# A change to a kernel

A Trainium2 kernel in Tile for eight cores. Each change is traced through the code before it is run; then its result is given, and at the end why.

## The inputs

From the reference program:

~~~python
kernel_name = 'mk_perceiver_d1_seqx_r2_b2b66c'
~~~

The reference program's inputs, by name, type and shape, before any split over the cores:

~~~text
x: bfloat16 [1, 256, 512]
ctx_1024: bfloat16 [1, 25088, 512]
L0_xattn_Wq: bfloat16 [512, 512]
L0_xattn_Wk: bfloat16 [512, 512]
L0_xattn_Wv: bfloat16 [512, 512]
L0_xattn_Wo: bfloat16 [512, 512]
L0_attn_Wqk: bfloat16 [512, 1024]
L0_attn_bqk: bfloat16 [1024]
L0_attn_Wv: bfloat16 [512, 512]
L0_attn_bv: bfloat16 [512]
L0_attn_Wn: bfloat16 [512, 16]
L0_attn_bn: bfloat16 [16]
L0_attn_Wo: bfloat16 [512, 512]
L0_attn_bo: bfloat16 [512]
L0_ffn_w1_w: bfloat16 [2048, 512]
L0_ffn_w1_s: bfloat16 [2048]
L0_ffn_w2_w: bfloat16 [2048, 512]
L0_ffn_w2_s: bfloat16 [2048]
L0_ffn_h1_w: bfloat16 [2048, 2048]
L0_ffn_h1_s: bfloat16 [2048]
L0_ffn_h2_w: bfloat16 [2048, 2048]
L0_ffn_h2_s: bfloat16 [2048]
L0_ffn_w3_w: bfloat16 [512, 2048]
L0_ffn_w3_s: bfloat16 [512]
~~~

## The kernel

This version passes the check below. Lines that stand in the diff are not repeated here, as marked.

~~~python
from contextlib import ExitStack
import numpy as np
import ml_dtypes
from concourse import mybir
import concourse.bass as bass
BF = mybir.dt.bfloat16
F32 = mybir.dt.float32
AF = mybir.ActivationFunctionType
ALU = mybir.AluOpType
ET = mybir.EngineType
ALL = [list(range(8))]
A2A = dict(rearrange="R p S f -> S p R f")
AG = dict(repeat="R p f -> S p R f")
AGC = dict(repeat="R p c t -> S p c R t")
C8 = ("core_a", "core_b", "hbm")
def input_shard_spec():
    return {
        "ctx_1024": (None, C8, None),
        "L0_attn_Wv": (None, C8),
        "L0_attn_bv": (C8,),
        "L0_attn_Wn": (None, C8),
        "L0_attn_bn": (C8,),
        "L0_ffn_w1_w": (C8, None),
        "L0_ffn_w1_s": (C8,),
        "L0_ffn_w2_w": (C8, None),
        "L0_ffn_w2_s": (C8,),
        "L0_ffn_h1_w": (C8, None),
        "L0_ffn_h1_s": (C8,),
        "L0_ffn_h2_w": (C8, None),
        "L0_ffn_h2_s": (C8,),
        "L0_ffn_w3_w": (C8, None),
# ... lines 32 to 38 stand in the diff
    for sg in range(2):
        b = 25 * sg
        for j in range(8):
            for gi in range(2):
                c = {0: 1, 1: 1, 7: 0.5}.get(j, 2)
                due = b - 1.2 if j == 0 else (b + 1.2 if j == 1 else b + 4 * (j - 1) - 0.6)
                if j == 7:
# ... lines 46 to 56 stand in the diff
    pro = [t[2] for t in pend if t[0] < -0.5]
    pend = [t for t in pend if t[0] >= -0.5]
    per = 10.0
    cyc = []
    credit = 8.0
    cur = None
    for n in range(NCYC):
        credit += per
        todo = []
        while True:
            if cur is None:
                for t in pend:
                    if t[1] <= n:
                        cur = [t, 0]
                        pend.remove(t)
                        break
                if cur is None:
                    break
            t, i = cur
            if credit < t[3][i] * 0.5 and t[0] >= n + 1:
                break
            credit -= t[3][i]
            todo.append((t[2], i))
            cur = [t, i + 1] if i + 1 < len(t[3]) else None
        credit = min(credit, 10.0)
        cyc.append(todo)
    tail = []
    if cur:
        tail += [(cur[0][2], i) for i in range(cur[1], len(cur[0][3]))]
    for t in pend:
        tail += [(t[2], i) for i in range(len(t[3]))]
    return pro, cyc, tail
def kernel(tc, ins, outs):
    nc = tc.nc
    with ExitStack() as st, tc.manual_schedule(engines={ET.PE, ET.DVE, ET.Activation, ET.Pool, ET.SP}):
        body(tc, nc, ins, outs, st)
def body(tc, nc, ins, outs, st):
    PS = bass.MemoryType.PSUM
    W = st.enter_context(tc.tile_pool(name="w", bufs=1))
    kvp = st.enter_context(tc.tile_pool(name="kvp", bufs=8))
    small = st.enter_context(tc.tile_pool(name="small", bufs=2))
    spool = st.enter_context(tc.tile_pool(name="sp", bufs=9))
    pm = st.enter_context(tc.tile_pool(name="pm", bufs=2, space=PS))
    st_ps = ExitStack()
    ps = st_ps.enter_context(tc.tile_pool(name="ps", bufs=3, space=PS))
    ident_np = np.eye(128, dtype=np.float32)
    ident_d = nc.inline_tensor(ident_np.astype(ml_dtypes.bfloat16))
    i128 = np.arange(128)
    mask_d = nc.inline_tensor((i128[:, None] <= i128[None, :]).astype(ml_dtypes.bfloat16))
    sel_np = np.zeros((8, 128, 4, 64), dtype=np.float32)
    for r in range(8):
        for f in range(64):
            d = 64 * r + f
            sel_np[r, d % 128, d // 128, f] = 1.0
# ... lines 111 to 117 stand in the diff
    nc.scalar.dma_start(out=ident[:], in_=ident_d[:, :])
    WkT = [W.tile([128, 4, 256], BF, name=f"WkT{h}") for h in range(2)]
    WqT = [W.tile([128, 4, 256], BF, name=f"WqT{h}") for h in range(2)]
    WvT = [W.tile([128, 4, 256], BF, name=f"WvT{h}") for h in range(2)]
    WoT = W.tile([128, 4, 512], BF, name="WoT")
    ctx = ins["ctx_1024"]
    chunk0 = [0, 256, 512, 1024, 1536, 2048, 2560, 3072]
    ntok = [256, 256, 512, 512, 512, 512, 512, 64]
    ctxT = [W.tile([128, 4, ntok[j]], BF, name=f"ctxT{j}") for j in range(8)]
    def loc(t):
        if t < 4:
            return t // 2, (t % 2) * 128
        return 1 + t // 4, (t % 4) * 128
    def tdma(out, in_):
        nc.sync.dma_start(out=out, in_=in_, transpose=True)
    def wload(wt, nm, h):
# ... lines 134 to 142 stand in the diff
    cload(3)
    wload(WkT, "Wk", 1)
    wload(WqT, "Wq", 1)
    wload(WvT, "Wv", 1)
    for j in range(4, 8):
        cload(j)
    tdma(WoT[:], ins["L0_xattn_Wo"][:, :])
    w1T = W.tile([128, 4, 256], BF, name="w1T")
    w2T = W.tile([128, 4, 256], BF, name="w2T")
    h1T = W.tile([128, 16, 256], BF, name="h1T")
    h2T = W.tile([128, 16, 256], BF, name="h2T")
    w3T = W.tile([128, 16, 64], BF, name="w3T")
    tdma(w1T[:], ins["L0_ffn_w1_w"][:, :])
    tdma(w2T[:], ins["L0_ffn_w2_w"][:, :])
    tdma(h1T[:], ins["L0_ffn_h1_w"][:, :])
    tdma(h2T[:], ins["L0_ffn_h2_w"][:, :])
    tdma(w3T[:], ins["L0_ffn_w3_w"][:, :])
    eps = 1e-5
    def layernorm(out, x, P):
        bs = small.tile([128, 6], F32, name="bs")
        ag = small.tile([128, 2], F32, name="ag")
        rs = small.tile([128, 1], F32, name="rs")
        nc.vector.bn_stats(bs[0:P, :], x)
        nc.vector.bn_aggr(ag[0:P, :], bs[0:P, :])
        nc.vector.tensor_scalar(out=ag[0:P, 1:2], in0=ag[0:P, 1:2], scalar1=eps, scalar2=None, op0=ALU.add)
        nc.gpsimd.tensor_tensor(out=rs[0:P, :], in0=ag[0:P, 1:2], in1=mhalf[0:P, :], op=ALU.pow)
        nc.vector.tensor_scalar(out=out, in0=x, scalar1=ag[0:P, 0:1], scalar2=rs[0:P, :], op0=ALU.subtract, op1=ALU.mult)
    wup = W.tile([128, 256], BF, name="wup")
    nc.vector.memset(wup[:], 0.0)
    wps = ps.tile([128, 2, 512], F32, name="wps", tag="s")
    for i in range(18):
        nc.tensor.matmul(wps[:, 0, 0:256], lhsT=wup[:, 0:128], rhs=wup[:], start=True, stop=True)
    hxT = W.tile([128, 4, 256], BF, name="hxT")
    bs = W.tile([128, 2, 6], F32, name="xbs")
    mv = W.tile([128, 2, 2], F32, name="xmv")
    rs = W.tile([128, 2], F32, name="xrs")
    for t in range(2):
        nc.vector.bn_stats(bs[:, t, :], xx[:, t, :])
# ... lines 181 to 194 stand in the diff
    VS = {}
    acc = [W.tile([128, 2, 256], F32, name=f"acc{sg}") for sg in range(2)]
    S = {}
    def do_q(gp):
        for g2 in range(2):
# ... lines 200 to 206 stand in the diff
        qp = live["t"]
        for q in range(4):
            f = (g % 2) * 128 + 32 * q
            nc.tensor.matmul(qp[32 * q:32 * q + 32, :], lhsT=WqT[g // 2][:, c, f:f + 32], rhs=hxT[:, c, :],
                             start=c == 0, stop=c == 3, tile_position=(0, 32 * q), skip_group_check=True)
        if c == 3:
            nc.vector.tensor_copy(qT[:, g, :], qp[:])
    live = {}
    def do_K(sg, gi, j, c):
        n = ntok[j]
        if c == 0:
            live["t"] = pm.tile([128, 512], F32, name="kp", tag="m")
        kp = live["t"]
        for q in range(4):
            nc.tensor.matmul(kp[32 * q:32 * q + 32, 0:n], lhsT=WkT[sg][:, c, gi * 128 + 32 * q:gi * 128 + 32 * q + 32],
                             rhs=ctxT[j][:, c, :], start=c == 0, stop=c == 3, tile_position=(0, 32 * q), skip_group_check=True)
# ... lines 223 to 229 stand in the diff
        if i == 0:
            live["t"] = pm.tile([128, 2, 256], F32, name="vp", tag="m")
        vp = live["t"]
        t2, c = i // 4, i % 4
        j, o = loc(2 * tp + t2)
        for q in range(lo // 32, hi // 32):
            nc.tensor.matmul(vp[32 * q:32 * q + 32, t2, :], lhsT=ctxT[j][:, c, o + 32 * q - lo:o + 32 * q - lo + 32],
                             rhs=WvT[sg][:, c, :], start=c == 0, stop=c == 3,
                             tile_position=(0, 32 * q), skip_group_check=True)
        if i == 4 * nt - 1:
            vt = kvp.tile([128, 2, 256], BF, name="vt", bufs=9)
            VS[sg, tp] = vt
            nc.vector.tensor_copy(vt[lo:hi, 0:nt, :], vp[lo:hi, 0:nt, :])
    def do_AV(sg, qd, k):
        ts = QUADS[sg][qd]
        nt = len(ts)
        if k == 0:
            live["t"] = pm.tile([128, 2, 256], F32, name="ap", tag="m")
        ap = live["t"]
        g2, t2 = k // nt, k % nt
        t = ts[t2]
        lo, hi = (0, 128) if t < 24 else (64 * sg, 64 * sg + 64)
        for i in range(4):
            f = g2 * 128 + 32 * i
            nc.tensor.matmul(ap[32 * i:32 * i + 32, g2, :], lhsT=VS[sg, t // 2][lo:hi, t % 2, f:f + 32],
                             rhs=S[sg, t][lo:hi, i, g2, :], start=t2 == 0, stop=t2 == nt - 1,
                             tile_position=(lo, 32 * i), skip_group_check=True)
# ... lines 257 to 264 stand in the diff
                                        in0=acc[sg][:].rearrange("p g (s t) -> p g s t", s=8),
                                        in1=ap[:].rearrange("p g (s t) -> p g s t", s=8), op=ALU.add)
# ... lines 267 to 272 stand in the diff
        s = spool.tile([128, 4, 2, 256], BF, name="S")
        if t < 24:
            parts = [(sg, 0, 128)]
        else:
            parts = [(0, 0, 64), (1, 64, 64)]
        for u, lo, P in parts:
            S[u, t] = s
        for g2 in range(2):
            for i in range(4):
                for u, lo, P in parts:
                    nc.tensor.matmul(pr[i // 2][lo:lo + P, i % 2, g2 * 256:g2 * 256 + 256],
                                     lhsT=KT[u, g2, j][32 * i:32 * i + 32, o:o + P],
                                     rhs=qT[32 * i:32 * i + 32, 2 * u + g2, :], start=True, stop=True,
                                     tile_position=(32 * i, lo), skip_group_check=True)
        for p in range(2):
# ... lines 288 to 294 stand in the diff
    def o_exchange(sg):
        if sg == 0:
            with tc.collective(replica_groups=ALL, shared_outs=[orecv[0][:]], sems=1) as cc:
                exchange(cc, 0, orecv[0][:].rearrange("p r g t -> p r (g t)"), osend[0][:].rearrange("p r g t -> p r (g t)"), A2A, orecv[0][:])
    def exchange(cc, k, out, inp, pat, whole):
# ... lines 300 to 305 stand in the diff
    nc.sync.dma_start(out=mask[:], in_=mask_d[:, :])
    Wqk = ins["L0_attn_Wqk"]
    aWqk = W.tile([128, 4, 128], BF, name="aWqk")
    bqk = W.tile([128, 1], BF, name="bqk")
    aWo = W.tile([64, 8, 512], BF, name="aWo")
    aWv = W.tile([128, 4, 64], BF, name="aWv")
    abv = W.tile([1, 64], BF, name="abv")
    aWn = W.tile([128, 4, 2], BF, name="aWn")
    abn = W.tile([1, 2], BF, name="abn")
    abo = W.tile([1, 512], BF, name="abo")
    scb = W.tile([128, 8], BF, name="scb")
    s3b = W.tile([128, 64], BF, name="s3b")
    xo = W.tile([32, 512], BF, name="xo")
    sel = W.tile([128, 4, 64], BF, name="sel")
    pid = nc.sync.partition_id()
    for i in range(2):
        nc.sync.dma_start(out=aWqk[:, :, 64 * i:64 * i + 64], in_=Wqk[:, bass.ds(pid * 64 + 512 * i, 64)].rearrange("(c p) f -> p c f", p=128))
        nc.sync.dma_start(out=bqk[64 * i:64 * i + 64, :], in_=ins["L0_attn_bqk"][bass.ds(pid * 64 + 512 * i, 64)].rearrange("(p o) -> p o", o=1))
    nc.sync.dma_start(out=aWv[:], in_=ins["L0_attn_Wv"][:, :].rearrange("(c p) f -> p c f", p=128))
    nc.sync.dma_start(out=abv[:], in_=ins["L0_attn_bv"][:].rearrange("(o f) -> o f", o=1))
    nc.sync.dma_start(out=aWn[:], in_=ins["L0_attn_Wn"][:, :].rearrange("(c p) f -> p c f", p=128))
    nc.sync.dma_start(out=abn[:], in_=ins["L0_attn_bn"][:].rearrange("(o f) -> o f", o=1))
    nc.sync.dma_start(out=aWo[:], in_=ins["L0_attn_Wo"][:, :].rearrange("(c p) f -> p c f", p=64))
    nc.sync.dma_start(out=abo[:], in_=ins["L0_attn_bo"][:].rearrange("(o f) -> o f", o=1))
    for i, k in enumerate(["w1_s", "w2_s", "h1_s", "h2_s"]):
        nc.sync.dma_start(out=scb[:, 2 * i:2 * i + 2], in_=ins["L0_ffn_" + k][:].rearrange("(m p) -> p m", p=128))
    nc.sync.dma_start(out=s3b[:], in_=ins["L0_ffn_w3_s"][:].partition_broadcast(128))
    nc.sync.dma_start(out=xo[:], in_=ins["x"][0, bass.ds(pid * 32, 32), :])
    nc.sync.dma_start(out=sel[:], in_=sel_d[bass.ds(pid * 128, 128), :, :])
    sc32 = W.tile([128, 8], F32, name="sc32")
    b32 = W.tile([128, 1], F32, name="b32")
    ones = W.tile([1, 256], BF, name="ones")
    onesF = W.tile([128, 128], BF, name="onesF")
    epsT = W.tile([128, 1], F32, name="epsT")
# ... lines 340 to 345 stand in the diff
        nc.vector.memset(ones[:], 1.0)
        nc.vector.memset(onesF[:], 1.0 / 512.0)
        nc.vector.memset(epsT[:], 1e-5)
        nc.vector.memset(zer[:], 0.0)
        for h in range(2):
            nc.vector.tensor_copy(Wnr[:, :, 32 * h:32 * h + 32], aWn[:, :, h:h + 1].to_broadcast([128, 4, 32]))
# ... lines 352 to 372 stand in the diff
    tc, nc, W, pm, ins, outs, st = (env[k] for k in ("tc", "nc", "W", "pm", "ins", "outs", "st"))
    pt = st.enter_context(tc.tile_pool(name="pt", bufs=5, space=bass.MemoryType.PSUM, reuse_waits="tile"))
    def bank(shape, nm):
# ... lines 376 to 381 stand in the diff
    eps = 1e-5
    TT, CP, STT = nc.vector.tensor_tensor, nc.vector.tensor_copy, nc.vector.scalar_tensor_tensor
    mm = nc.tensor.matmul
    aT = W.tile([128, 4, 8, 32], BF, name="aT")
# ... lines 386 to 450 stand in the diff
            mm(qps[0:64, :], lhsT=aWqk[:, c, 0:64], rhs=aT[:, c, :, :], start=c == 0, stop=c == 3, tile_position=(0, 0), skip_group_check=True)
            mm(kps[64:128, :], lhsT=aWqk[:, c, 64:128], rhs=aT[:, c, :, :], start=c == 0, stop=c == 3, tile_position=(0, 64), skip_group_check=True)
        akT = W.tile([64, 256], BF, name="akT")
# ... lines 454 to 464 stand in the diff
            for h in range(2):
                dst = (spd[h][:, 0, :], spo[h][:], spd[h][:, 1, :])[blk]
                kl = 128 if blk == 2 else 0
# ... lines 468 to 487 stand in the diff
            for h in range(2):
                mm(cp[32 * h:32 * h + 32, 0:128] if j == 0 else cp[32 * h:32 * h + 32, 128:256],
                   lhsT=av[:, sl, 32 * h:32 * h + 32], rhs=sb(h),
                   start=j < 2, stop=j != 1, skip_group_check=True, tile_position=(0, 32 * h))
# ... lines 492 to 554 stand in the diff
~~~

## The check

Each version is built for the chip and then run in the instruction-level simulator with its race detector on. The run must end, and the outputs must be finite and agree with the reference within bounds. A version can fail by a data race, a semaphore race, a deadlock, NaN or inf, wrong values, a read of memory that it has not written, or a refusal by the build. The simulator fills memory that was never written with NaN and refuses most reads of bytes that still belong to an earlier tile. Tile gives a tile its slot at its first write; tiles of one tag take their slots in the order in which the code first writes them, while other ready work may be reordered; a deadlock over slots is found when the kernel is built. The race detector takes semaphore waits and drains, with what follows from them, as order. Queue order serves between TensorE's matmuls and transposes, except in the row-tile case below; on another engine it does not order a compute instruction's write after an earlier compute instruction's read, whatever the distance. It also counts as data races, when nothing orders them, two engines on one PSUM bank and 32-partition quadrant, reads included; two matmuls from different row tiles of one tiling mode into one bank and quadrant; and two Pool instructions in which different Q7 cores both read or both write the same 16 partitions, the cores being counted from each operand's start partition. A wait on an engine's compute instruction covers its earlier compute instructions. Most reads of SBUF or PSUM bytes last written under another tensor's name are refused, padding included.

## Change 1, to the kernel above

~~~diff
--- before.py
+++ after.py
@@ -32,7 +32,7 @@
         "L0_ffn_w3_s": (C8,),
     }
 QUADS = [[(0, 1, 2, 3), (4, 5, 6, 7), (8, 9, 10, 11), (12, 13, 14, 15), (16, 17, 18, 19), (20, 21, 22, 23, 24)],
-         [(0, 1, 2, 3, 24), (4, 5, 6, 7), (8, 9, 10, 11), (12, 13, 14, 15), (16, 17, 18, 19), (20, 21, 22), (23,)]]
+         [(0, 1, 2, 3, 24), (4, 5, 6, 7), (8, 9, 10, 11), (12, 13, 14, 15), (16, 17, 18, 19), ]]
 NCYC = 49
 def plan():
     pend = []
@@ -46,11 +46,12 @@
                     due = 22.6
                 pend.append((due + 0.1 * gi, -99, ("K", sg, gi, j), [c] * 4))
         for tp in range(13):
-            pend.append((b + 4 * (tp // 2) + 4.4 if tp < 12 else 26.5, -99, ("V", sg, tp), [1] * (8 if tp < 12 else 4)))
+            pend.append((min(b + 4 * (tp // 2) + 4.4, 47.0) if tp < 12 else 26.5, -99, ("V", sg, tp), [1] * (8 if tp < 12 else 4)))
         for qd, ts in enumerate(QUADS[sg]):
             hi = max(t for t in ts if t < 24 or sg == 0) + 1
-            rel = b + hi + (0 if (sg, qd) == (1, 5) else 1)
-            pend.append((b + hi + 2.6, rel, ("AV", sg, qd), [1] * (2 * len(ts))))
+            pend.append((b + hi + 2.6, b + hi + 1, ("AV", sg, qd), [1] * (2 * len(ts))))
+    pend.append((48.5, 47, ("INJ",), [1] * 4))
+    pend.append((48.6, 48, ("AVF",), [1] * 6))
     for g in (2, 3):
         pend.append((20.0 + 0.1 * g, -99, ("Q", g), [1] * 4))
     pend.sort(key=lambda t: (t[0], t[2]))
@@ -111,7 +112,7 @@
     sel_d = nc.inline_tensor(sel_np.reshape(1024, 4, 64).astype(ml_dtypes.bfloat16))
     mhalf = W.tile([128, 1], F32, name="mhalf")
     nc.gpsimd.memset(mhalf[:], -0.5)
-    xx = W.tile([128, 2, 512], BF, name="xx")
+    xx = W.tile([128, 2, 512], BF, name="xx", tag="xx")
     for t in range(2):
         nc.sync.dma_start(out=xx[:, t, :], in_=ins["x"][0, t * 128:(t + 1) * 128, :])
     ident = W.tile([128, 128], BF, name="ident")
@@ -134,9 +135,9 @@
         tdma(wt[h][:], ins["L0_xattn_" + nm][256 * h:256 * h + 256, :])
     def cload(j):
         tdma(ctxT[j][:], ctx[0, chunk0[j]:chunk0[j] + ntok[j], :])
-    wload(WqT, "Wq", 0)
     wload(WkT, "Wk", 0)
     cload(0)
+    wload(WqT, "Wq", 0)
     cload(1)
     wload(WvT, "Wv", 0)
     cload(2)
@@ -181,14 +182,16 @@
         nc.vector.bn_aggr(mv[:, t, :], bs[:, t, :])
     nc.vector.tensor_scalar(out=rs[:], in0=mv[:, :, 1], scalar1=eps, scalar2=None, op0=ALU.add)
     nc.gpsimd.tensor_tensor(out=rs[:], in0=rs[:], in1=mhalf[:].to_broadcast([128, 2]), op=ALU.pow)
-    hx = W.tile([128, 2, 512], BF, name="hx")
+    hx = W.tile([128, 2, 512], BF, name="hx", tag="hx")
     for t in range(2):
         nc.vector.tensor_scalar(out=hx[:, t, :], in0=xx[:, t, :], scalar1=mv[:, t, 0:1], scalar2=rs[:, t:t + 1], op0=ALU.subtract, op1=ALU.mult)
-    def hx_T():
-        for t in range(2):
-            tp = pm.tile([128, 4, 128], BF, name="tp", tag="m")
-            for c in range(4):
-                nc.tensor.transpose(tp[:, c, :], hx[:, t, c * 128:(c + 1) * 128], ident[:])
+    def hx_T(t):
+        tp = pm.tile([128, 4, 128], BF, name="tp", tag="m")
+        for c in range(4):
+            nc.tensor.transpose(tp[:, c, :], hx[:, t, c * 128:(c + 1) * 128], ident[:])
+        if t:
+            nc.scalar.activation(hxT[:, :, t * 128:(t + 1) * 128], tp[:], AF.Identity)
+        else:
             nc.vector.tensor_copy(hxT[:, :, t * 128:(t + 1) * 128], tp[:])
     qT = W.tile([128, 4, 256], BF, name="qT")
     KT = {}
@@ -200,7 +203,10 @@
             qp = pm.tile([128, 256], F32, name="qp", tag="m")
             for c in range(4):
                 nc.tensor.matmul(qp[:], lhsT=WqT[gp][:, c, g2 * 128:(g2 + 1) * 128], rhs=hxT[:, c, :], start=c == 0, stop=c == 3)
-            nc.vector.tensor_copy(qT[:, 2 * gp + g2, :], qp[:])
+            if g2:
+                nc.scalar.activation(qT[:, 2 * gp + g2, :], qp[:], AF.Identity)
+            else:
+                nc.vector.tensor_copy(qT[:, 2 * gp + g2, :], qp[:])
     def do_Q(g, c):
         if c == 0:
             live["t"] = pm.tile([128, 256], F32, name="qp", tag="m")
@@ -223,7 +229,10 @@
         if c == 3:
             kt = kvp.tile([128, 512], BF, name="kt", bufs=8)
             KT[sg, gi, j] = kt
-            nc.vector.tensor_copy(kt[:, 0:n], kp[:, 0:n])
+            if sg == 0 and j == 0:
+                nc.scalar.activation(kt[:, 0:n], kp[:, 0:n], AF.Identity)
+            else:
+                nc.vector.tensor_copy(kt[:, 0:n], kp[:, 0:n])
     def do_V(sg, tp, i):
         nt = 2 if tp < 12 else 1
         lo, hi = (0, 128) if tp < 12 else (64 * sg, 64 * sg + 64)
@@ -257,8 +266,8 @@
         if k == 2 * nt - 1:
             if qd == 0:
                 nc.vector.tensor_copy(acc[sg][:], ap[:])
-            elif qd == len(QUADS[sg]) - 1:
-                if sg == 0:
+            elif sg == 0 and qd == len(QUADS[sg]) - 1:
+                if True:
                     for wt in (WoT, w1T, w2T, h1T, h2T, w3T):
                         nc.vector.tensor_copy(osend[0][:, 0, 0, 0:1], wt[:, 0, 0:1])
                 nc.vector.tensor_tensor(out=osend[sg][:].rearrange("p s g t -> p g s t"),
@@ -267,6 +276,33 @@
                 o_exchange(sg)
             else:
                 nc.vector.tensor_tensor(out=acc[sg][:], in0=acc[sg][:], in1=ap[:], op=ALU.add)
+    fin = []
+    aa = W.tile([128, 2, 2, 256], BF, name="aa", tag="xx")
+    ahi, alo = aa[:, 0], aa[:, 1]
+    def do_INJ(k):
+        if k == 0:
+            nc.vector.tensor_copy(ahi, acc[1][:])
+            nc.vector.tensor_tensor(out=alo, in0=acc[1][:], in1=ahi, op=ALU.subtract)
+            fin.extend(pm.tile([128, 256], F32, name="fin", tag="m") for _ in range(2))
+        for i in range(4):
+            nc.tensor.matmul(fin[k % 2][32 * i:32 * i + 32, :], lhsT=ident[:, 32 * i:32 * i + 32],
+                             rhs=(ahi, alo)[k // 2][:, k % 2, :], start=k < 2, stop=False,
+                             tile_position=(0, 32 * i), skip_group_check=True)
+    def do_AVF(k):
+        t, g2 = 20 + k // 2, k % 2
+        for i in range(4):
+            f = g2 * 128 + 32 * i
+            nc.tensor.matmul(fin[g2][32 * i:32 * i + 32, :], lhsT=VS[1, t // 2][:, t % 2, f:f + 32],
+                             rhs=S[1, t][:, i, g2, :], start=False, stop=t == 23,
+                             tile_position=(0, 32 * i), skip_group_check=True)
+    def o_final():
+        for g2 in range(2):
+            o = osend[1][:, :, g2, :]
+            i = fin[g2][:].rearrange("p (s t) -> p s t", s=8)
+            if g2:
+                nc.scalar.activation(o, i, AF.Identity)
+            else:
+                nc.vector.tensor_copy(o, i)
     def do_scores(sg, t):
         j, o = loc(t)
         pr = [ps.tile([128, 2, 512], F32, name="sc", tag="s") for _ in range(2)]
@@ -288,7 +324,7 @@
             nc.scalar.activation(s[:, 2 * p:2 * p + 2, :, :], pr[p][:].rearrange("p i (g q) -> p i g q", g=2),
                                  AF.Sigmoid, scale=float(32 ** -0.5))
     def run(task, i):
-        {"K": do_K, "V": do_V, "AV": do_AV, "Q": do_Q}[task[0]](*task[1:], i)
+        {"K": do_K, "V": do_V, "AV": do_AV, "Q": do_Q, "INJ": do_INJ, "AVF": do_AVF}[task[0]](*task[1:], i)
     osend = [W.tile([128, 8, 2, 32], BF, name=f"osend{sg}") for sg in range(2)]
     orecv = [W.tile([128, 8, 2, 32], BF, name=f"orecv{sg}") for sg in range(2)]
     oT = [W.tile([128, 2, 32], BF, name=f"oT{sg}") for sg in range(2)]
@@ -300,6 +336,11 @@
         inc = cc.remote_dma_broadcast_einops(out, inp, remote_sem=cc.sems[k], **pat)
         cc.wait_inc(cc.sems[k], inc, acquire=[whole])
     def o_reduce(sg):
+        if sg == 1:
+            with nc.allow_low_precision("bf16 sum result"):
+                for g2 in range(2):
+                    nc.vector.tensor_reduce(out=oT[sg][:, g2, :], in_=orecv[sg][:, :, g2, :].rearrange("p r t -> p t r"), axis=mybir.AxisListType.X, op=ALU.add)
+            return
         with nc.allow_low_precision("bf16 sum result"):
             nc.vector.tensor_reduce(out=oT[sg][:], in_=orecv[sg][:].rearrange("p r g t -> p g t r"), axis=mybir.AxisListType.X, op=ALU.add)
     mask = W.tile([128, 128], BF, name="mask")
@@ -340,6 +381,33 @@
     zer = W.tile([128, 128], BF, name="zer")
     Wnr = W.tile([128, 4, 64], BF, name="Wnr")
     bnr = W.tile([1, 64], BF, name="bnr")
+    WoC = W.tile([128, 4, 512], BF, name="WoC")
+    aWoC = W.tile([64, 8, 512], BF, name="aWoC")
+    aboC = W.tile([1, 512], BF, name="aboC")
+    xoh = W.tile([32, 512], BF, name="xoh")
+    xol = W.tile([32, 512], BF, name="xol")
+    xof = W.tile([32, 512], F32, name="xof", tag="hx")
+    wm = W.tile([128, 16], F32, name="wm")
+    def centre(step):
+        if step < 4:
+            nc.vector.tensor_reduce(out=wm[:, step:step + 1], in_=WoT[:, step, :], axis=mybir.AxisListType.X, op=ALU.add)
+            nc.vector.tensor_scalar(out=wm[:, step:step + 1], in0=wm[:, step:step + 1], scalar1=1.0 / 512.0, scalar2=None, op0=ALU.mult)
+            nc.gpsimd.tensor_scalar(out=WoC[:, step, :], in0=WoT[:, step, :], scalar1=wm[:, step:step + 1], scalar2=None, op0=ALU.subtract)
+        elif step < 12:
+            k = step - 4
+            nc.vector.tensor_reduce(out=wm[0:64, step:step + 1], in_=aWo[:, k, :], axis=mybir.AxisListType.X, op=ALU.add)
+            nc.vector.tensor_scalar(out=wm[0:64, step:step + 1], in0=wm[0:64, step:step + 1], scalar1=1.0 / 512.0, scalar2=None, op0=ALU.mult)
+            nc.gpsimd.tensor_scalar(out=aWoC[:, k, :], in0=aWo[:, k, :], scalar1=wm[0:64, step:step + 1], scalar2=None, op0=ALU.subtract)
+        elif step == 12:
+            nc.vector.tensor_reduce(out=wm[0:1, 12:13], in_=abo[:], axis=mybir.AxisListType.X, op=ALU.add)
+            nc.vector.tensor_scalar(out=wm[0:1, 12:13], in0=wm[0:1, 12:13], scalar1=1.0 / 512.0, scalar2=None, op0=ALU.mult)
+            nc.gpsimd.tensor_scalar(out=aboC[:], in0=abo[:], scalar1=wm[0:1, 12:13], scalar2=None, op0=ALU.subtract)
+        else:
+            nc.vector.tensor_reduce(out=wm[0:32, 13:14], in_=xo[:], axis=mybir.AxisListType.X, op=ALU.add)
+            nc.vector.tensor_scalar(out=wm[0:32, 13:14], in0=wm[0:32, 13:14], scalar1=1.0 / 512.0, scalar2=None, op0=ALU.mult)
+            nc.gpsimd.tensor_scalar(out=xof[:], in0=xo[:], scalar1=wm[0:32, 13:14], scalar2=None, op0=ALU.subtract)
+            nc.gpsimd.tensor_copy(xoh[:], xof[:])
+            nc.gpsimd.tensor_tensor(out=xol[:], in0=xof[:], in1=xoh[:], op=ALU.subtract)
     def tail_consts():
         nc.vector.tensor_copy(sc32[:], scb[:])
         nc.vector.tensor_copy(b32[:], bqk[:])
@@ -352,21 +420,29 @@
             nc.vector.tensor_copy(bnr[:, 32 * h:32 * h + 32], abn[:, h:h + 1].to_broadcast([1, 32]))
         nc.vector.tensor_tensor(out=w3T[:], in0=w3T[:], in1=s3b[:].rearrange("p (o f) -> p o f", o=1).to_broadcast([128, 16, 64]), op=ALU.mult)
     pro, cyc, tail = plan()
-    hx_T()
-    for t in pro:
-        for i in range(4):
-            run(t, i)
+    assert pro == [("K", 0, 0, 0), ("K", 0, 1, 0)], pro
+    for i in range(4):
+        run(pro[0], i)
+    hx_T(0)
+    hx_T(1)
+    for i in range(4):
+        run(pro[1], i)
     do_q(0)
     for n in range(NCYC):
         do_scores(n // 25, n % 25)
         for t, i in cyc[n]:
             run(t, i)
-        if n == 30:
+        if n == 29:
             tail_consts()
+        if 30 <= n < 44:
+            centre(n - 30)
         if n == 38:
             o_reduce(0)
     for t, i in tail:
         run(t, i)
+    do_AVF(6)
+    do_AVF(7)
+    o_final()
     st_ps.close()
     tail_body(locals())
 def tail_body(env):
@@ -376,6 +452,7 @@
         return pt.tile(shape, F32, name=nm, tag="t")
     osend, orecv, oT, o_reduce, exchange = (env[k] for k in ("osend", "orecv", "oT", "o_reduce", "exchange"))
     WoT, w1T, w2T, h1T, h2T, w3T = (env[k] for k in ("WoT", "w1T", "w2T", "h1T", "h2T", "w3T"))
+    WoC, aWoC, aboC, xoh, xol = (env[k] for k in ("WoC", "aWoC", "aboC", "xoh", "xol"))
     aWqk, aWv, abv, abo, aWo, Wnr, bnr, ones, onesF, zer, sc32, b32, xo, sel, mask, ident, epsT, wup = (
         env[k] for k in ("aWqk", "aWv", "abv", "abo", "aWo", "Wnr", "bnr", "ones", "onesF", "zer", "sc32", "b32", "xo",
                          "sel", "mask", "ident", "epsT", "wup"))
@@ -386,65 +463,75 @@
     fT = W.tile([128, 4, 8, 32], BF, name="fT")
     rT = W.tile([128, 4, 8, 32], BF, name="rT")
     crecv = W.tile([64, 8, 32], BF, name="crecv")
-    hall = [[W.tile([128, 8, 2, 128], BF, name=f"hall{l}{h}") for h in range(2)] for l in range(3)]
+    hall = [[[W.tile([128, 8, 128], BF, name=f"hall{l}{h}{m}") for m in range(2)] for h in range(2)] for l in range(3)]
     yall = [W.tile([128, 8, 64], BF, name=f"yall{h}") for h in range(2)]
     dps = pt.tile([128, 512], F32, name="dps", tag="d", bufs=1)
     def warm(k):
         for _ in range(k):
             mm(dps[:, 0:128], lhsT=wup[:, 0:128], rhs=wup[:, 0:128], start=True, stop=True)
-    shared = [orecv[1], aT, crecv, fT, rT] + [t for l in hall for t in l] + yall
+    shared = [orecv[1], aT, crecv, fT, rT] + [t for l in hall for h in l for t in h] + yall
     with tc.collective(replica_groups=ALL, shared_outs=[t[:] for t in shared], sems=len(shared)) as cc:
         sem = {id(t): k for k, t in enumerate(shared)}
         def xch(whole, out, inp, pat):
             exchange(cc, sem[id(whole)], out, inp, pat, whole[:])
         xch(orecv[1], orecv[1][:].rearrange("p r g t -> p r (g t)"), osend[1][:].rearrange("p r g t -> p r (g t)"), A2A)
-        x1p = pm.tile([128, 4, 32], F32, name="x1p", tag="m")
-        mm(x1p[:].rearrange("p d t -> p (d t)"), lhsT=zer[:], rhs=zer[:], start=True, stop=False, skip_group_check=True)
+        def zeroed(nm):
+            p = bank([128, 4, 32], nm)
+            mm(p[:].rearrange("p d t -> p (d t)"), lhsT=zer[:], rhs=zer[:], start=True, stop=False, skip_group_check=True)
+            return p
+        def add(p, d, w, r, last=False):
+            mm(p[:, d, :], lhsT=w[..., d * 128:(d + 1) * 128], rhs=r, start=False, stop=last, skip_group_check=True)
+        x1p = zeroed("x1p")
         for d in range(4):
-            mm(x1p[:, d, :], lhsT=xo[:, d * 128:(d + 1) * 128], rhs=ident[0:32, 0:32], start=False, stop=False, skip_group_check=True)
+            add(x1p, d, xoh, ident[0:32, 0:32])
+            add(x1p, d, xol, ident[0:32, 0:32])
             for k in range(2):
-                mm(x1p[:, d, :], lhsT=WoT[:, k, d * 128:(d + 1) * 128], rhs=oT[0][:, k, :], start=False, stop=False, skip_group_check=True)
+                add(x1p, d, WoC[:, k, :], oT[0][:, k, :])
         warm(20)
         o_reduce(1)
-        for d in range(4):
-            for k in range(2):
-                mm(x1p[:, d, :], lhsT=WoT[:, 2 + k, d * 128:(d + 1) * 128], rhs=oT[1][:, k, :], start=False, stop=k == 1, skip_group_check=True)
+        for k in range(2):
+            for d in range(4):
+                add(x1p, d, WoC[:, 2 + k, :], oT[1][:, k, :], k == 1)
         junk = W.tile([128, 1], F32, name="junk")
         def prefetch(func):
             nc.scalar.activation(junk[:], epsT[:], func)
         def ln_T(src, nm, extra=None):
-            x = W.tile([128, 4, 32], F32, name="x" + nm)
-            xb = W.tile([128, 4, 32], BF, name="xb" + nm)
-            if extra is None:
-                CP(xb[:], src)
-                CP(x[:], src)
-            else:
-                TT(out=xb[:], in0=src, in1=extra, op=ALU.add)
-                TT(out=x[:], in0=src, in1=extra, op=ALU.add)
-            xc = W.tile([128, 4, 32], F32, name="xc" + nm)
             sq = W.tile([128, 4, 32], BF, name="sq" + nm)
             hs = W.tile([128, 4, 32], BF, name="hs" + nm)
             sd = W.tile([128, 32], F32, name="sd" + nm)
-            mp = bank([128, 32], "mp")
-            warm(3)
-            for c in range(4):
-                mm(mp[:], lhsT=onesF[:], rhs=xb[:, c, :], start=c == 0, stop=c == 3)
-            warm(6)
-            b = lambda ap: ap.rearrange("p (o t) -> p o t", o=1).to_broadcast([128, 4, 32])
-            TT(out=xc[:], in0=x[:], in1=b(mp[:]), op=ALU.subtract)
-            TT(out=sq[:], in0=xc[:], in1=xc[:], op=ALU.mult)
+            if extra is None:
+                xc = src
+                nc.scalar.activation(sq[:], xc, AF.Square)
+            else:
+                x = W.tile([128, 4, 32], F32, name="x" + nm)
+                xc = x[:]
+                TT(out=xc, in0=src, in1=extra, op=ALU.add)
+                TT(out=sq[:], in0=xc, in1=xc, op=ALU.mult)
             vp = bank([128, 32], "vp")
+            warm(4)
             for c in range(4):
                 mm(vp[:], lhsT=onesF[:], rhs=sq[:, c, :], start=c == 0, stop=c == 3)
             nc.scalar.activation(sd[:], vp[:], AF.Sqrt, bias=epsT[:])
             nc.vector.reciprocal(sd[:], sd[:])
-            TT(out=hs[:], in0=xc[:], in1=b(sd[:]), op=ALU.mult)
-            return x, xb, hs
+            b = lambda ap: ap.rearrange("p (o t) -> p o t", o=1).to_broadcast([128, 4, 32])
+            TT(out=hs[:], in0=xc, in1=b(sd[:]), op=ALU.mult)
+            return hs
         prefetch(AF.Sqrt)
-        x1, x1b, hs1 = ln_T(x1p[:], "a")
+        hs1 = ln_T(x1p[:], "a")
+        x1c = W.tile([128, 4, 32], F32, name="x1c")
+        CP(x1c[:], x1p[:])
         prefetch(AF.Exp)
         xch(aT, aT[:], hs1[:], AGC)
-        warm(26)
+        xfp = bank([128, 4, 32], "xfp")
+        mm(xfp[:].rearrange("p d t -> p (d t)"), lhsT=zer[:], rhs=zer[:], start=True, stop=False, skip_group_check=True)
+        for d in range(4):
+            add(xfp, d, xo, ident[0:32, 0:32])
+            add(xfp, d, abo, ones[:, 0:32])
+            for k in range(4):
+                add(xfp, d, WoT[:, k, :], oT[k // 2][:, k % 2, :], k == 3)
+        xf = W.tile([128, 4, 32], F32, name="xf")
+        CP(xf[:], xfp[:])
+        warm(16)
         qps = bank([128, 256], "qps")
         kps = bank([128, 256], "kps")
         for c in range(4):
@@ -454,11 +541,10 @@
         aqT = W.tile([64, 256], BF, name="aqT")
         nc.vector.tensor_scalar(out=aqT[:], in0=qps[0:64, :], scalar1=b32[0:64, :], scalar2=None, op0=ALU.add)
         nc.scalar.activation(akT[:], kps[64:128, :], AF.Identity, bias=b32[64:128, :])
-        vps = pm.tile([128, 2, 64], F32, name="vps", tag="m")
-        for s in range(2):
-            for c in range(4):
-                mm(vps[:, s, :], lhsT=aT[:, c, 4 * s:4 * s + 4, :].rearrange("p r t -> p (r t)"), rhs=aWv[:, c, :], start=c == 0, stop=False)
-            mm(vps[:, s, :], lhsT=ones[:, 0:128], rhs=abv[:], start=False, stop=True)
+        np_ = pm.tile([64, 256], F32, name="np_", tag="m")
+        for c in range(4):
+            mm(np_[:], lhsT=Wnr[:, c, :], rhs=aT[:, c, :, :], start=c == 0, stop=False)
+        mm(np_[:], lhsT=bnr[:], rhs=ones[:], start=False, stop=True)
         spd = [bank([128, 2, 128], f"spd{h}") for h in range(2)]
         spo = [bank([128, 128], f"spo{h}") for h in range(2)]
         for blk in range(3):
@@ -468,20 +554,21 @@
                 ql = 0 if blk == 0 else 128
                 mm(dst, lhsT=akT[32 * h:32 * h + 32, kl:kl + 128], rhs=aqT[32 * h:32 * h + 32, ql:ql + 128],
                    start=True, stop=True, skip_group_check=True, tile_position=(32 * h, 0))
-        np_ = pm.tile([64, 256], F32, name="np_", tag="m")
-        for c in range(4):
-            mm(np_[:], lhsT=Wnr[:, c, :], rhs=aT[:, c, :, :], start=c == 0, stop=False)
-        mm(np_[:], lhsT=bnr[:], rhs=ones[:], start=False, stop=True)
+        vps = pm.tile([128, 2, 64], F32, name="vps", tag="m")
+        for s in range(2):
+            for c in range(4):
+                mm(vps[:, s, :], lhsT=aT[:, c, 4 * s:4 * s + 4, :].rearrange("p r t -> p (r t)"), rhs=aWv[:, c, :], start=c == 0, stop=False)
+            mm(vps[:, s, :], lhsT=ones[:, 0:128], rhs=abv[:], start=False, stop=True)
         av = W.tile([128, 2, 64], BF, name="av")
         en = W.tile([64, 256], F32, name="en")
         asd = [W.tile([128, 2, 128], BF, name=f"asd{h}") for h in range(2)]
         aso = [W.tile([128, 128], BF, name=f"aso{h}") for h in range(2)]
-        CP(av[:], vps[:])
         mk = mask[:].rearrange("p (o t) -> p o t", o=1).to_broadcast([128, 2, 128])
+        nc.scalar.activation(en[:], np_[:], AF.Exp, scale=-1.0)
         for h in range(2):
             TT(out=asd[h][:], in0=spd[h][:], in1=mk, op=ALU.mult)
             nc.scalar.activation(aso[h][:], spo[h][:], AF.Identity)
-        nc.scalar.activation(en[:], np_[:], AF.Exp, scale=-1.0)
+        nc.scalar.activation(av[:], vps[:], AF.Identity)
         prefetch(AF.Sqrt)
         cp = pm.tile([64, 256], F32, name="cp", tag="m")
         for j, (sl, sb) in enumerate(((0, lambda h: asd[h][:, 0, :]), (0, lambda h: aso[h][:]), (1, lambda h: asd[h][:, 1, :]))):
@@ -492,63 +579,66 @@
         csend = W.tile([64, 8, 32], BF, name="csend")
         TT(out=csend[:].rearrange("p s t -> p (s t)"), in0=cp[:], in1=en[:], op=ALU.mult)
         xch(crecv, crecv[:], csend[:], A2A)
-        x2p = pm.tile([128, 4, 32], F32, name="x2p", tag="m")
-        mm(x2p[:].rearrange("p d t -> p (d t)"), lhsT=zer[:], rhs=zer[:], start=True, stop=False, skip_group_check=True)
+        x2p = zeroed("x2p")
         for d in range(4):
-            mm(x2p[:, d, :], lhsT=abo[:, d * 128:(d + 1) * 128], rhs=ones[:, 0:32], start=False, stop=False, skip_group_check=True)
+            add(x2p, d, aboC, ones[:, 0:32])
         warm(16)
-        for d in range(4):
-            for k in range(8):
-                mm(x2p[:, d, :], lhsT=aWo[:, k, d * 128:(d + 1) * 128], rhs=crecv[:, k, :], start=False, stop=k == 7, skip_group_check=True)
-        x2, x2b, hs2 = ln_T(x2p[:], "f", extra=x1[:])
+        for k in range(8):
+            for d in range(4):
+                add(x2p, d, aWoC[:, k, :], crecv[:, k, :], k == 7)
+        hs2 = ln_T(x2p[:], "f", extra=x1c[:])
         prefetch(AF.Silu)
         xch(fT, fT[:], hs2[:], AGC)
+        xgp = zeroed("xgp")
+        for k in range(8):
+            for d in range(4):
+                add(xgp, d, aWo[:, k, :], crecv[:, k, :], k == 7)
+        x2b = W.tile([128, 4, 32], BF, name="x2b")
+        TT(out=x2b[:], in0=xgp[:], in1=xf[:], op=ALU.add)
         xch(rT, rT[:], x2b[:], AGC)
-        warm(24)
+        warm(10)
         hid = {}
+        def send(l, h, m, ho):
+            xch(hall[l][h][m], hall[l][h][m][:], ho[:], AG)
         def glu(h):
-            pa = [bank([128, 2, 128], f"pg{i}") for i in range(2)]
-            for i, w in enumerate((w1T, w2T)):
-                for m in range(2):
+            for m in range(2):
+                pa = [bank([128, 128], f"pg{i}") for i in range(2)]
+                for i, w in enumerate((w1T, w2T)):
                     for c in range(4):
-                        mm(pa[i][:, m, :], lhsT=w[:, c, m * 128:(m + 1) * 128], rhs=fT[:, c, 4 * h:4 * h + 4, :], start=c == 0, stop=c == 3)
-            ho = W.tile([128, 2, 128], BF, name=f"ho0{h}")
-            for m in range(2):
+                        mm(pa[i][:], lhsT=w[:, c, m * 128:(m + 1) * 128], rhs=fT[:, c, 4 * h:4 * h + 4, :], start=c == 0, stop=c == 3)
+                ho = W.tile([128, 128], BF, name=f"ho0{h}{m}")
                 g1 = W.tile([128, 128], F32, name=f"g1{h}{m}")
-                nc.scalar.activation(g1[:], pa[0][:, m, :], AF.Silu, scale=sc32[:, m:m + 1])
-                STT(out=ho[:, m, :], in0=pa[1][:, m, :], scalar=sc32[:, 2 + m:3 + m], in1=g1[:], op0=ALU.mult, op1=ALU.mult)
+                nc.scalar.activation(g1[:], pa[0][:], AF.Silu, scale=sc32[:, m:m + 1])
+                STT(out=ho[:], in0=pa[1][:], scalar=sc32[:, 2 + m:3 + m], in1=g1[:], op0=ALU.mult, op1=ALU.mult)
+                send(0, h, m, ho)
             if h == 1:
                 prefetch(AF.Gelu)
-            hid[0, h] = ho
-        def send(l, h):
-            xch(hall[l][h], hall[l][h][:].rearrange("p r m t -> p r (m t)"), hid[l, h][:].rearrange("p m t -> p (m t)"), AG)
         def layer(l, h, wT, si):
-            ho = W.tile([128, 2, 128], BF, name=f"ho{l}{h}")
             for m in range(2):
+                ho = W.tile([128, 128], BF, name=f"ho{l}{h}{m}")
                 pp = bank([128, 128], f"pp{m}")
-                for k in range(16):
-                    mm(pp[:], lhsT=wT[:, k, m * 128:(m + 1) * 128], rhs=hall[l - 1][h][:, k // 2, k % 2, :], start=k == 0, stop=k == 15)
-                nc.scalar.activation(ho[:, m, :], pp[:], AF.Gelu, scale=sc32[:, si + m:si + m + 1])
-            hid[l, h] = ho
+                for kk in range(16):
+                    k = (kk % 8) * 2 + kk // 8
+                    mm(pp[:], lhsT=wT[:, k, m * 128:(m + 1) * 128], rhs=hall[l - 1][h][k % 2][:, k // 2, :], start=kk == 0, stop=kk == 15)
+                nc.scalar.activation(ho[:], pp[:], AF.Gelu, scale=sc32[:, si + m:si + m + 1])
+                send(l, h, m, ho)
         def last(h):
             yp = pm.tile([128, 64], F32, name="yp", tag="m")
             for c in range(4):
                 mm(yp[:], lhsT=rT[:, c, 4 * h:4 * h + 4, :].rearrange("p r t -> p (r t)"), rhs=sel[:, c, :], start=c == 0, stop=False)
-            for k in range(16):
-                mm(yp[:], lhsT=hall[2][h][:, k // 2, k % 2, :], rhs=w3T[:, k, :], start=False, stop=k == 15)
+            for kk in range(16):
+                k = (kk % 8) * 2 + kk // 8
+                mm(yp[:], lhsT=hall[2][h][k % 2][:, k // 2, :], rhs=w3T[:, k, :], start=False, stop=kk == 15)
             yo = W.tile([128, 64], BF, name=f"yo{h}")
             CP(yo[:], yp[:])
             xch(yall[h], yall[h][:], yo[:], AG)
             nc.sync.dma_start(out=outs[0][0, h * 128:(h + 1) * 128, :], in_=yall[h][:].rearrange("p r f -> p (r f)"))
         for h in range(2):
             glu(h)
-            send(0, h)
-        warm(16)
+        warm(12)
         for h in range(2):
             layer(1, h, h1T, 4)
-            send(1, h)
         for h in range(2):
             layer(2, h, h2T, 6)
-            send(2, h)
         for h in range(2):
             last(h)
~~~

### Trace

1. The diff, in order.
- QUADS[1] loses tokens 20 to 23.
- plan caps V dues at 47.0, makes the AV release uniform, and adds INJ (4 steps, release 47) and AVF (6 steps, release 48).
- xx and hx get explicit tags.
- The Wq load moves after cload(0).
- hx_T takes t. Some copies out of PSUM move to ACT.
- The sg 1 branch leaves the last-quad path of do_AV.
- `aa` (tag xx), fin (tag m), do_INJ, do_AVF and o_final are new.
- o_reduce(1) is split by g2.
- WoC, aWoC, aboC, xoh, xol, xof (tag hx), wm and centre are new.
- The prologue is reordered, tail_consts moves to n 29, and centre runs at n 30 to 43.
- The tail gets x1p from centred weights, a new ln_T, x1c, xfp/xf, np_ before vps, and xgp/x2b.
- hall is split by m (12 tiles), with sends per m.

2. Plan. K(0,gi,0) has dues -1.2 and -1.1, and j = 1 has 1.2, so the assert on `pro` holds. A task due before n+1 is never deferred for credit. For sg 1, AV(1,4) is due at 47.6 with release 46, and V(1,10) and V(1,11) at 47.0. INJ at 48.5 sorts behind all of them, and all are released by n = 47. acc[1] is therefore complete at INJ. AVF runs in cycle 48 after do_scores(1, 23), with k = 0..5 giving t = 20, 20, 21, 21, 22, 22; then `do_AVF(6)` and `do_AVF(7)` take t = 23.

3. Do the fin tiles starve tag m? They take both of its slots. After INJ only AVF remains, and it makes no m tile; np_ follows o_final. First writes go fin[0] at k 0, fin[1] at k 1, as created. No cycle arises here.

4. S and V slots. S index 48 needs index 39 (t = 14), read by AV(1,3), due 43.6 and so issued by cycle 43. V(1,11) is vt number 25 and needs number 16, V(1,2), read by AV(1,1) long before. Both close.

5. fin arithmetic. `start=k < 2` opens each bank quadrant by quadrant. The Trainium skill's PSUM page says the first matmul clears the bits over its bank and quadrants, and later ones add where the bit is set. Columns 32i of ident reproduce rows 32i of ahi, then alo is added, then AVF. All have 128 rows at row position 0. o_final reads fin[0] on DVE and fin[1] on ACT, which are separate banks.

6. Shared tags. xx is 2 x 512 x 2 = 2048 bytes per partition; aa is 2 x 2 x 256 x 2 = 2048. xx is last read in making hx. xof is 512 x 4 = 2048 against hx's 2048, and hx is last read by the transposes in the prologue. ahi and alo are both written before the INJ matmuls, and xof is written before xoh and xol read it. These close.

7. centre. At n = 30, step 0 reads WoT after its transpose DMA; step 4 takes aWo, step 12 abo, step 13 (n = 43) xo. Every Pool operand is SBUF and starts at partition 0, so each core keeps its own 16 partitions. The wm columns are disjoint. Subtracting the mean over the 512 output columns centres the sum, so x1p is x1 less its mean, and ln_T needs only the variance. x2 centred is x2p + x1c, which is consistent.

8. Tail PSUM. Tag t has 5 slots in the order x1p, vp, xfp, qps, kps, then spd0, spd1, spo0, spo1, x2p, vp, xgp on slots already released. DVE reads x1p after the reciprocal, which waits on ACT's Sqrt and so covers Square. Each pg tile has one reader. cp takes np_'s slot after the Exp. No cycle over PSUM.

9. Exchanges. hall[l][h][m] is [128, 8, 128] and the sends are [128, 128], matching AG. Readers use `k % 2` for m and `k // 2` for the core, and kk runs over all 16 values of k. `shared` has 5 + 12 + 2 = 19 entries, and sems follows its length.

10. New SBUF names in W, a pool with bufs=1. What decides a shared slot there? `W.tile(..., name=f"WkT{h}")` in a comprehension gives two tiles that live together, and before the change ln_T's `x` was named "xa", then "xf", while the first was still read as `extra`. With one slot per tag, the tag must therefore come from the name. In the other direction, kt is repeated under one name with bufs=8 and rotates. Two W tiles of one name therefore share a single slot.

11. Are the new names distinct? ho0{h}{m} against ho{l}{h}{m} with l of 1 or 2 are distinct, and so is g1{h}{m}. sqa, hsa, sda and sqf, hsf, sdf are distinct, and x1c is single. The new residual is `xf = W.tile([128, 4, 32], F32, name="xf")`. In ln_T, the branch with `extra` makes `x = W.tile([128, 4, 32], F32, name="x" + nm)`, and the call is `ln_T(x2p[:], "f", extra=x1c[:])`. That name is also "xf".

12. Do their lives overlap? `CP(xf[:], xfp[:])` comes first, in the shadow of the aT exchange, and takes the slot. ln_T "f" then writes `TT(out=xc, in0=src, in1=extra, op=ALU.add)`, the first write of the second "xf", which needs the first released. The last read of the first is `TT(out=x2b[:], in0=xgp[:], in1=xf[:], op=ALU.add)`, written after ln_T returns. Both are DVE instructions under manual_schedule, with the engine's order as written, and one tag's order of first writes is fixed as well.

13. The loop is therefore closed: the write of x in ln_T waits for the release of xf, the release waits for the x2b addition, and that addition stands behind the write on DVE. In the old code "xf" was created once. Nothing in the printed lines gives the second tile its own tag or a second buffer.

14. Remaining points. The SBUF total is not formed here. `w[..., d * 128:(d + 1) * 128]` is plain indexing of the last dimension. The reduces into bf16 in o_reduce stand under allow_low_precision.

15. Weighing. The slot wait on "xf" holds on every schedule and is found while the kernel is built, before any simulated value. No other suspicion stayed open. The forecast is a deadlock over the one slot of "xf".

Verdict before the run: it deadlocks (chance of passing: 5 in 100).

### Result

The version deadlocked.

~~~text
concourse.bass_interp.DeadlockException: Deadlock detected!
Tile xf_3206 (needed by I-3207, InstTensorTensor from kernel.py::508) is waiting for a slot of tag 'xf' (without tag= or offset=, a tile's tag is its name) of pool 'w' (bufs=1); all of that tag's slots are held by xf_3066.
If the tiles on a line above must be live at the same time, raise bufs= for their tag or give some of them another tag.
Core 0, ins I-3208, InstTensorTensor from kernel.py::509 deadlocked waiting for instruction I-3207, InstTensorTensor from kernel.py::508 to complete in instruction I-3208
Core 0, ins I-3214, InstMatmult from kernel.py::513 deadlocked waiting for instruction I-3208, InstTensorTensor from kernel.py::509 to complete in instruction I-3214
Core 0, ins I-3215, InstMatmult from kernel.py::513 deadlocked waiting for instruction I-3208, InstTensorTensor from kernel.py::509 to complete in instruction I-3215
Core 0, ins I-3215, InstMatmult from kernel.py::513 deadlocked waiting for instruction I-3214, InstMatmult from kernel.py::513 to start in instruction I-3215
Core 0, ins I-3216, InstMatmult from kernel.py::513 deadlocked waiting for instruction I-3215, InstMatmult from kernel.py::513 to start in instruction I-3216
Core 0, ins I-3218, InstActivation from kernel.py::514 deadlocked waiting for instruction I-3217, InstMatmult from kernel.py::513 to complete in instruction I-3218
Core 0, ins I-3219, InstReciprocal from kernel.py::515 deadlocked waiting for
~~~

## Trying a fix

Steps 11 to 13 found it: xf_3066 is the residual written by `CP(xf[:], xfp[:])`, and xf_3206 is ln_T's `x`, whose addition I-3207 waits; I-3208 follows. The residual's new name set it off, so it gets another. No other printed name repeats.

~~~diff
--- before.py
+++ after.py
@@ -530,5 +530,5 @@
             for k in range(4):
                 add(xfp, d, WoT[:, k, :], oT[k // 2][:, k % 2, :], k == 3)
-        xf = W.tile([128, 4, 32], F32, name="xf")
+        xf = W.tile([128, 4, 32], F32, name="xfull")
         CP(xf[:], xfp[:])
         warm(16)
~~~

With its own tag, the residual keeps its slot until the x2b addition, and ln_T's `x` takes a free one, so I-3207 no longer waits for a later instruction. The price is 4 x 32 x 4 = 512 bytes per partition, and the total in SBUF is not formed here. The deadlock may also have hidden a race or wrong values in the large change; the trace found none, so passing is likely. Chance of passing: 83 in 100.

The patched version passed the check.

The run confirms the cause: with a tag of its own, the residual no longer holds `x`'s slot, and the whole check passes, though not on a chip. The patch cures the fault for the check and gives up 512 bytes per partition, nothing of the change. "No other printed name repeats" is too wide: `name="kt", bufs=8` repeats on purpose in `kvp` and rotates. It holds for tiles of `w` that live together.

## Why change 1 failed

In a pool with `bufs=1`, a tile without `tag=` or `offset=` has its name as its tag, so two tiles of one name that give no `bufs=` of their own share one slot, as the message states. That the x2b read keeps the slot held is inferred from the code. Before the change there was no separate residual tile: `ln_T` created "xa" and "xf" once each, which kept these lines safe.

On a chip. The build stops while the instructions are being ordered, so no program exists and nothing reaches a chip.

The trace in hindsight. The forecast was right. Steps 10 to 13 decided it: the tag taken from the name, the two tiles named "xf", the overlap of their lives, and the loop through the x2b addition. The message settles the naming rule that step 10 inferred from the passing code. Step 14's SBUF total stayed open; the patched version needs one slot more than the failing one, for "xfull", and was built, so the space suffices. Step 7 needs the loads of `WoT`, `aWo`, `abo` and `xo` to come before `centre`; those DMAs are printed ahead of it.

To carry over. When a change adds a tile to a pool with bufs=1, compare its tag, which is its name where no `tag=` or `offset=` is given, with every tag of that pool, names built from strings in helpers such as `"x" + nm` included; if two agree, the tiles give no larger `bufs=` of their own, and a use of the first tile stands behind the second's first write, by queue order or by dependency, the slot wait can never end.
